# A change to a kernel

A Trainium2 kernel in raw Bass. Each change is traced through the code before it is run; then its result is given, and at the end why.

## The inputs

The reference program's inputs, by name, type and shape:

~~~text
L0_attn_a_x: float32 [4, 2048, 256]
L0_attn_a_Wq: float32 [256, 256]
L0_attn_a_bq: float32 [256]
L0_attn_a_Wk: float32 [256, 256]
L0_attn_a_bk: float32 [256]
L0_attn_a_Wv: float32 [256, 256]
L0_attn_a_bv: float32 [256]
L0_attn_a_Wo: float32 [256, 256]
L0_attn_a_bo: float32 [256]
L0_attn_b_W_KQV: float32 [768, 256]
L0_attn_b_W_O: float32 [256, 256]
L0_ffn_scores: float32 [1024, 8]
L0_ffn_expert_weights: float32 [1024, 2]
L0_ffn_expert_indices: int32 [1024, 2]
L0_ffn_w1: float32 [8, 256, 1024]
L0_ffn_w2: float32 [8, 1024, 256]
L0_ffn_bias: float32 [256]
~~~

## The kernel

This version passes the check below. Parts that the changes do not touch are left out, as marked.

~~~python
from contextlib import ExitStack
import numpy as np
import concourse.bass as bass
from concourse import mybir
F32 = mybir.dt.float32
BF16 = mybir.dt.bfloat16
I32 = mybir.dt.int32
ALU = mybir.AluOpType
ACT = mybir.ActivationFunctionType
AX_X = mybir.AxisListType.X
P = 128
B, L, D = 4, 2048, 256
H, DH = 16, 16
KD = D // P
TT = L // P
QW = 512
NQ = L // QW
E, FF, TOPK = 8, 1024, 2
FT = 1024
NFT = FT // P
NF = FF // P
EPS = 1e-5
MASKED = -1e30
LOWEST = -3.0e38
SLOTS = 4
GROUP = 4
NPART = 6
Q_PARTS = (0, 0, 0, 1, 1, 2)
K_PARTS = (0, 1, 2, 0, 1, 0)
POS = 12
UNITS = sum(4 * (qt + 1) for qt in range(NQ))
BLOCKS = sum(4 * (qt + 1) for qt in range(NQ))
LOADS = 2 * NPART
CONSTS = 16 * 13
BLOCK = [(qt, kb, max(0, P * (kb - 4 * qt))) for qt in reversed(range(NQ)) for kb in range(4 * qt + 4)]
UNIT = [(qb, kc, QW if kc < qt else P * (qb - 4 * qt + 1))
        for qt in reversed(range(NQ)) for qb in range(4 * qt, 4 * qt + 4) for kc in range(qt + 1)]
HI_UNITS = sum(1 for qb, _, _ in UNIT if qb >= TT // 2)
LO, HI = -1, -2
LO_STEP, HI_STEP = 5, 33
FIRST_LO = next(n for n, x in enumerate(BLOCK) if x[0] == 1)
def stream(with_next):
    return [([n] if with_next else []) + ([LO] if n == LO_STEP else []) +
            ([HI] if with_next and n == HI_STEP else []) for n in range(BLOCKS)]
FIRST_STREAM = list(range(UNITS)) + [HI]
ITEMS = UNITS + 2
MBANKS = 3
assert ITEMS % MBANKS == 0
LAST_GROUP = {3: 3, 6: 2, 8: 1, 9: 0}
FIRST_GROUP = {0: 3, 4: 2, 7: 1, 9: 0}
GROUPS = BLOCKS // 4
ROT = 8
PV_LAG = 6
SUM_STEP, TURN_STEP = 4, 7
ACC_STEP = {19: 3, 31: 2, 39: 1}
def steps_of(h):
    return [(0, n) for n in range(ROT, BLOCKS)] + [(1, n) for n in range(ROT)]
def projections():
    seq = [("q", u) for u in range(2 * NQ)] + [("v", t) for t in range(TT // 2)]
    rest = [x for i in range(TT // 2) for x in (("v", TT // 2 + i), ("q", 2 * NQ + i))]
    done = 0
    for i, x in enumerate(rest):
        seq.append(x)
        while done < len(FIRST_STREAM) * (i + 1) // len(rest):
            seq.append(("m", done))
            done += 1
    return seq
PROJECTIONS = projections()
JOBS = [x for x in PROJECTIONS if x[0] != "m"]
def build(nc, x_in, w_a, wo_a, bqk_a, bv_a, bo_a, w_b, wo_b, cos_t, sin_t, q_pos, k_pos, ones_rows,
          ident_in, mask_in, sel_in, e_w, e_idx, w1, w2, fbias, out):
    x_a = nc.dram_tensor("x_after_a", (B * L, D), F32, kind="Internal").ap()
    x_raw = nc.dram_tensor("x_before_ffn", (B * FT, D), F32, kind="Internal").ap()
    with ExitStack() as ctx:
        def sb(name, shape, dt=F32):
            return ctx.enter_context(nc.sbuf_tensor(name, shape, dt))
        def sem(name):
            return ctx.enter_context(nc.semaphore(name))
# ... lines 79 to 83 left out
        v_all = sb("v_all", [P, TT, D])
        v_head = sb("v_head", [P, 2, TT, 2 * DH])
        probs = sb("probs", [P, 8, QW])
        acc_sb = sb("acc_sb", [P, NQ, QW])
        osum = sb("osum", [P, QW])
        wqkv = sb("wqkv", [P, KD, 5 * D])
        wo = sb("wo", [P, KD, D])
# ... lines 91 to 95 left out
        identb = sb("identb", [P, P], BF16)
        mask = sb("mask", [P, QW], BF16)
        early = sb("early", [P, P], BF16)
        sel = sb("sel", [P, 2 * DH])
# ... lines 100 to 106 left out
        rstd = sb("rstd", [P, TT])
        part_max = sb("part_max", [P, TT, NQ])
        negmax = sb("negmax", [P, TT])
        cres = sb("cres", [P, 2, TT // 2])
        cpart = sb("cpart", [P, 2, 3, TT // 2], BF16)
        crow = sb("crow", [3 * TT // 2, 2, P], BF16)
        recip = sb("recip", [P, NQ, 4])
        ewt = sb("ewt", [P, NFT, TOPK])
        eix = sb("eix", [P, NFT, TOPK], I32)
# ... lines 116 to 121 left out
        stacks = stack_f[:, :].bitcast(BF16).rearrange("p (a n) -> p a n", n=L)
        qf, res, rot1, rot2 = (probs[:, 2 * i:2 * i + 2, :] for i in range(4))
        epick = probs[:, 0, 0:E * NFT * TOPK].rearrange("p (e t k) -> p e t k", e=E, t=NFT)
        o_t = acc_sb[:, :, 0:D]
        staged = parts_f[:, 6 * L // 2:6 * L // 2 + TT * D].rearrange("p (t d) -> p t d", d=D)
        w1_sb = stack_f[:, 0:2 * KD * FF].rearrange("p (s k f) -> p s k f", s=2, k=KD)
        w2_sb = stack_f[:, 2 * KD * FF:].rearrange("p (s f d) -> p s f d", s=2, f=NF)
        hid = parts_f[:, 0:2 * NF * QW].rearrange("p (s f n) -> p s f n", s=2, f=NF)
        facc = v_all[:, 0:NFT, :]
        def part(proj, half, i):
            return parts[:, (half * 2 + proj) * 3 + i, :]
        def q_stack(s):
            return stacks[:, 2 * s, :]
        def k_stack(s):
            return stacks[:, 2 * s + 1, :]
        ps_s = ctx.enter_context(nc.psum_tensor("ps_s", [P, 3, QW], F32))
        ps_m = ctx.enter_context(nc.psum_tensor("ps_m", [P, MBANKS, QW], F32))
        ps_acc = ctx.enter_context(nc.psum_tensor("ps_acc", [P, QW], F32))
        ps_o = ctx.enter_context(nc.psum_tensor("ps_o", [P, QW], F32))
        c_ps = [ps_m[:, i, 0:P // 2].bitcast(BF16) for i in range(MBANKS)]
        def ring(i):
            return (ps_s[:, 0, :], ps_s[:, 1, :], ps_s[:, 2, :], ps_acc[:, :])[i % 4]
        def s_bank(j, n):
            return (n + j) % 3, (1, 4, 4)[n] if j == 0 and n < 3 else 3
# ... lines 146 to 149 left out
        xn_in = sem("xn_in")
        x_stored = sem("x_stored")
        ones_in = sem("ones_in")
        q_scaled = sem("q_scaled")
# ... lines 154 to 179 left out
        pv_mm = sem("pv_mm")
        acc_out = sem("acc_out")
        sum_mm = sem("sum_mm")
        sum_out = sem("sum_out")
        o_mm = sem("o_mm")
        recip_out = sem("recip_out")
        o_norm = sem("o_norm")
        stack_free = sem("stack_free")
        ot_mm = sem("ot_mm")
# ... lines 189 to 201 left out
        c_row = (POS + 16 * NPART, 16 * NPART)
        assert H == TT == 4 * NQ
        def upto(per, ly, b16, n, more=0):
            return b16 * per + (per * (ly * B * H + n) + more)
        def item_count(ly, hb, h, at):
            if h is None:
                return upto(ITEMS, ly, hb, 0, at)
            return upto(ITEMS, ly, hb, h, len(FIRST_STREAM) + at)
        def turned(ly, b16, n):
            return b16 + (ly * (B * TT + NFT) + n)
        def item_at(more, n):
            return sum(len(x) for x in stream(more)[:n])
        def freed(ly, b16, kind, i):
            return ((res_out, rotated)[ly] if kind == "q" else v_ready,
                    b16 + (i + 1 if ly and kind == "q" else ly * B * TT + i + 1))
        block = ctx.enter_context(nc.Block())
        @block.sync
        def _(sp):
# ... lines 220 to 225 left out
            def weights(ly):
                w, w_o = ((w_a, wo_a), (w_b, wo_b))[ly]
                n = w.shape[1]
                sp.dma_start(wqkv[:, :, 0:n], w.rearrange("(k p) n -> p k n", p=P)).then_inc(weights_in, 16)
                sp.dma_start(wo[:, :, :], w_o.rearrange("(k p) n -> p k n", p=P)).then_inc(weights_in, 16)
                for s in range(SLOTS):
                    sp.dma_start(k_stack(s)[c_row[ly]:c_row[ly] + 3, :], ones_rows).then_inc(ones_in, 16)
            def load_stack(ly, b16, h):
                s = h % SLOTS
                half, r = h // 8, 16 * (h % 8)
                sp.wait_ge(stack_free, upto(1, ly, b16, h, 1))
                sp.sem_inc(passed, 1)
                if h % 8 == 0:
                    sp.wait_ge(qk_split, upto(1, ly, b16, 8 * half + 8))
                for stack, source, proj in ((q_stack(s), Q_PARTS, 0), (k_stack(s), K_PARTS, 1)):
                    for g, i in enumerate(source):
                        to = prod_row[ly] + 16 * g
                        sp.dma_start(stack[to:to + 16, :], part(proj, half, i)[r:r + 16, :]).then_inc(stack_in[s], 16)
                if ly == 0:
                    sp.dma_start(q_stack(s)[0:POS, :], q_pos[h]).then_inc(stack_in[s], 16)
                    sp.dma_start(k_stack(s)[0:POS, :], k_pos[h]).then_inc(stack_in[s], 16)
            def load_rows(ly, b16, h, g):
                s = h % SLOTS
                first = (TT // 2 * P, 0)[g]
                if g:
                    before = item_count(ly, b16, h, LO_STEP + 1 if h + 1 < H else 0)
                elif h == 0:
                    before = item_count(ly, b16, None, UNITS)
                else:
                    before = item_count(ly, b16, h - 1, HI_STEP + 2)
                sp.wait_ge(item_used, before + 1)
                for i in range(3):
                    row = q_stack(s)[c_row[ly] + i:c_row[ly] + i + 1, first:first + TT // 2 * P]
                    sp.dma_start(row, crow[TT // 2 * i:TT // 2 * (i + 1), g, :]).then_inc(rows_in[g][s], 16)
            def rows_of(x, b, n=TT):
                return x.rearrange("(b t p) d -> p b t d", p=P, t=n)[:, bass.ds(b, 1), :, :]\
                    .rearrange("p o t d -> p (o t) d")
            stored = 32 * B + 16
            def batch(ly, b, last):
                b16 = b * TT
                x_from = (x_in, x_a)[ly]
                for h in range(3):
                    load_stack(ly, b16, h)
                load_rows(ly, b16, 0, 0)
                load_rows(ly, b16, 0, 1)
                sp.wait_ge(x_stored, b * 32 + ly * stored)
                sp.sem_inc(passed, 1)
                sp.dma_start(xb[:, :, :], rows_of(x_from, b)).then_inc(xb_in, 16)
                sp.wait_ge(xn_turned, turned(ly, b16, TT))
                sp.sem_inc(passed, 1)
                if last:
                    sp.dma_start(xn[:, 0:NFT, :], rows_of(x_raw, 0, NFT)).then_inc(xn_in, 16)
                else:
                    sp.dma_start(xn[:, :, :], rows_of(x_from, b + 1)).then_inc(xn_in, 16)
                for h in range(H):
                    if h + 3 < H:
                        load_stack(ly, b16, h + 3)
                    if h + 1 < H:
                        load_rows(ly, b16, h + 1, 0)
                        load_rows(ly, b16, h + 1, 1)
                sp.wait_ge((x_ready, y_added)[ly], upto(1, ly, b16, TT))
                sp.sem_inc(passed, 1)
                sp.dma_start(rows_of(x_raw, b, NFT), xb[:, 0:NFT, :]).then_inc(x_stored, 16)
                sp.wait_ge(x_staged, upto(1, ly, b16, TT))
                sp.sem_inc(passed, 1)
                sp.dma_start(rows_of((x_a, out)[ly], b), staged).then_inc(x_stored, 16)
            for ly in range(2):
                weights(ly)
                sp.dma_start(xn[:, :, :], rows_of((x_in, x_a)[ly], 0)).then_inc(xn_in, 16)
                with sp.Fori(0, B - 1) as b:
                    batch(ly, b, False)
                batch(ly, B - 1, True)
                sp.wait_ge(x_stored, ly * stored + 32 * B)
                sp.dma_start(xb[:, 0:NFT, :], rows_of(x_raw, 0, NFT)).then_inc(xb_in, 16)
                with sp.Fori(0, E // 2) as ep:
                    for s in range(2):
                        sp.wait_ge(fy_mm, ly * E * NFT + ep * 2 * NFT + s * NFT + 1)
                        sp.sem_inc(passed, 1)
                        sp.dma_start(w1_sb[:, s, :, :], w1[bass.ds(2 * ep + s, 1), :, :]
                                     .rearrange("o (k p) f -> p (o k) f", p=P)).then_inc(ew_in[s], 16)
                        sp.dma_start(w2_sb[:, s, :, :], w2[bass.ds(2 * ep + s, 1), :, :]
                                     .rearrange("o (f p) d -> p (o f) d", p=P)).then_inc(ew_in[s], 16)
                sp.wait_ge(ffn_out, (ly + 1) * NFT)
                to = (x_a, out)[ly][0:FT, :].rearrange("(t p) d -> p t d", p=P)
                sp.dma_start(to, xb[:, 0:NFT, :]).then_inc(x_stored, 16)
                sp.wait_ge(x_stored, (ly + 1) * stored)
        @block.gpsimd
        def _(pool):
            pool.memset(v_head[:, :, :, :], 1.0).then_inc(pool_step, 1)
            pool.memset(zeros[:, :], 0.0).then_inc(pool_step, 1)
            pool.wait_ge(pool_step, 2)
            steps = 2
            per_group = 3
            def copy_v_head(slot, h):
                pool.sem_inc(passed, 1)
                pool.tensor_copy(v_head[:, slot, :, 0:DH], v_all[:, :, bass.ds(DH * h, DH)])\
                    .then_inc(v_head_ready, 1)
            def split_max(ly, hb, h, g):
                cols = (slice(TT // 2, TT), slice(0, TT // 2))[g]
                pool.wait_ge(m_ready, upto(2, ly, hb, h, g + 1))
                pool.sem_inc(passed, 1)
                pool.tensor_copy(cpart[:, g, 0, :], negmax[:, cols]).then_inc(pool_step, 1)
                pool.wait_ge(pool_step, upto(2 * per_group, ly, hb, h, steps + g * per_group + 1))
                pool.tensor_tensor(cres[:, g, :], negmax[:, cols], cpart[:, g, 0, :], ALU.subtract)\
                    .then_inc(pool_step, 1)
                pool.wait_ge(pool_step, upto(2 * per_group, ly, hb, h, steps + g * per_group + 2))
                pool.sem_inc(passed, 1)
                pool.tensor_copy(cpart[:, g, 1, :], cres[:, g, :]).then_inc(pool_step, 1)
                pool.wait_ge(pool_step, upto(2 * per_group, ly, hb, h, steps + g * per_group + 3))
                pool.tensor_tensor(cpart[:, g, 2, :], cres[:, g, :], cpart[:, g, 1, :], ALU.subtract)\
                    .then_inc(c_ready, 1)
            def head(ly, hb, h, slot, col_head):
                split_max(ly, hb, h, 0)
                split_max(ly, hb, h, 1)
                copy_v_head(slot, col_head)
            for ly in range(2):
                with pool.Fori(0, B) as b:
                    b16 = b * TT
                    for u in range(4 * NQ):
                        if ly:
                            pool.wait_ge(rotated, b16 + (u + 1))
                            if u >= 2:
# ... lines 348 to 350 left out
                        else:
                            half, proj, n = u // 8, u // 4 % 2, u % 4
                            p2, p3 = (part(proj, half, i)[:, n * QW:(n + 1) * QW] for i in (1, 2))
                            pool.wait_ge(part2_out, upto(1, ly, b16, u + 1))
                            pool.tensor_tensor(p3, res[:, u % 2, :], p2, ALU.subtract).then_inc(qk_split, 1)
                    split_max(ly, b16, 0, 0)
                    pool.wait_ge(v_ready, upto(1, ly, b16, TT))
                    copy_v_head(0, 0)
                    split_max(ly, b16, 0, 1)
                    with pool.Fori(0, (H - 2) // 2) as i:
                        hb = b16 + 2 * i
                        for j in range(2):
                            head(ly, hb, j + 1, (j + 1) % 2, 2 * i + j + 1)
                    head(ly, b16, H - 1, (H - 1) % 2, H - 1)
                    for t in range(TT):
                        pool.wait_ge((x_ready, y_added)[ly], upto(1, ly, b16, t + 1))
                        pool.tensor_tensor(staged[:, t, :], xb[:, t, :], fb_bc[:, :], ALU.add).then_inc(x_staged, 1)
                pool.wait_ge(xb_in, 16 * (ly + 1) * (B + 1))
                done = steps + (ly + 1) * 2 * B * H * per_group
                for t in range(NFT):
                    pool.wait_ge(fy_added, (ly + 1) * E * NFT)
                    pool.tensor_tensor(xb[:, t, :], xb[:, t, :], facc[:, t, :], ALU.add).then_inc(pool_step, 1)
                for t in range(NFT):
                    pool.wait_ge(pool_step, done + t + 1)
                    pool.tensor_tensor(xb[:, t, :], xb[:, t, :], fb_bc[:, :], ALU.add).then_inc(ffn_out, 1)
                steps += NFT
        @block.scalar
        def _(act):
            def turn_out(ly, b16, n):
                for t in range(n):
                    act.wait_ge(xn_turned, turned(ly, b16, t + 1))
                    act.activation(xT[:, :, t * P:(t + 1) * P],
                                   ps_m[:, t % MBANKS, 0:D].rearrange("p (k n) -> p k n", k=KD), ACT.Copy)\
                        .then_inc(xT_ready, 1)
            def std(norm):
                act.wait_ge(var_ready, norm + 1)
                act.activation(sd[:, :], vpe[:, :], ACT.Sqrt).then_inc(sd_ready, 1)
            def acc_evac(ly, hb, h, qt):
                act.wait_ge(pv_mm, upto(GROUPS, ly, hb, h, {3: 4, 2: 7, 1: 9, 0: 10}[qt]))
                if qt == NQ - 1:
                    act.wait_ge(sum_mm, upto(1, ly, hb, h, 0))
                act.activation(acc_sb[:, qt, :], ps_acc[:, :], ACT.Copy).then_inc(acc_out, 1)
            def exp_block(ly, hb, h, j, n, opening):
                qt, kb, q0 = BLOCK[n]
                act.wait_ge(s_mm, upto(BLOCKS, ly, hb, h, n + 1))
                if not opening:
                    act.wait_ge(pv_mm, upto(GROUPS, ly, hb, h, n // 4 - 1))
                act.activation(probs[:, n % 8, 0:QW - q0], ps_s[:, s_bank(j, n)[0], q0:QW], ACT.Exp)\
                    .then_inc(exp_done, 1)
            def head(ly, hb, h, j, more, after):
                for dh, n in steps_of(h):
                    if not dh or more:
                        exp_block(ly, hb, h + dh, (j + dh) % GROUP, n, False)
                    if not dh and n in ACC_STEP:
                        acc_evac(ly, hb, h, ACC_STEP[n])
                    if not more and not dh and n == 28:
                        std(after)
                    if dh and n == SUM_STEP - 1:
                        acc_evac(ly, hb, h, 0)
                    if dh and n == SUM_STEP + 1:
                        act.wait_ge(sum_mm, upto(1, ly, hb, h, 1))
                        act.activation(osum[:, :], ps_o[:, :], ACT.Copy).then_inc(sum_out, 1)
            def place(u, i):
                half, proj, n = u // 8, u // 4 % 2, u % 4
                return part(proj, half, i)[:, n * QW:(n + 1) * QW]
            def part1(ly, b16, u):
                half, proj = u // 8, u // 4 % 2
                if u == 2 * NQ:
                    act.wait_ge(x_stored, b16 * 2 + ly * (32 * B + 16))
                if ly == 0:
                    act.wait_ge(qk_mm, upto(1, ly, b16, u + 1))
                    act.activation(place(u, 0), ring(JOBS.index(("q", u))), ACT.Identity,
                                   bias=bqk[:, proj, half:half + 1]).then_inc(part1_out, 1)
                else:
                    act.wait_ge(roped, b16 + (u + 1))
                    act.activation(place(u, 0), qf[:, u % 2, :], ACT.Copy).then_inc(part1_out, 1)
            def part2(ly, b16, u):
                act.wait_ge(res_out, upto(1, ly, b16, u + 1))
                act.activation(place(u, 1), res[:, u % 2, :], ACT.Copy).then_inc(part2_out, 1)
            act.wait_ge(consts_in, CONSTS)
            act.activation(bqk[:, 0, :], bqk[:, 0, :], ACT.Copy, scale=DH ** -0.5).then_inc(q_scaled, 1)
            for ly in range(2):
                act.wait_ge(weights_in, 32 * (ly + 1))
                for at in ((0,), (0, 3 * D))[ly]:
                    act.activation(wqkv[:, :, at:at + D], wqkv[:, :, at:at + D], ACT.Copy, scale=DH ** -0.5)\
                        .then_inc(q_scaled, 1)
                if ly == 0:
                    act.wait_ge(q_scaled, 1)
                std(ly * (B + 1))
                with act.Fori(0, B) as b:
                    b16 = b * TT
                    turn_out(ly, b16, TT)
                    for kind, i in PROJECTIONS:
                        if kind == "v" and ly:
                            act.wait_ge(v_mm, upto(1, ly, b16, i + 1))
                            act.activation(v_all[:, i, :], ring(2 * JOBS.index((kind, i)))[:, 0:D], ACT.Copy)\
                                .then_inc(v_ready, 1)
                        if kind == "q":
                            if i % (2 * NQ) >= ly:
                                part1(ly, b16, i - ly)
                            if i % (2 * NQ) >= ly + 1:
                                part2(ly, b16, i - ly - 1)
                            if i % (2 * NQ) == 2 * NQ - 1:
                                for k in range(i - ly + 1, i + 1):
                                    part2(ly, b16, k - 1)
                                    part1(ly, b16, k)
                                part2(ly, b16, i)
                    for n in range(ROT):
                        exp_block(ly, b16, 0, 0, n, True)
                    with act.Fori(0, H // GROUP - 1) as i:
                        hb = b16 + GROUP * i
                        for j in range(GROUP):
                            head(ly, hb, j, j, True, None)
                    for j in range(GROUP):
                        h = H - GROUP + j
                        head(ly, b16, h, j, h + 1 < H, b + (ly * (B + 1) + 1))
                    for t in range(TT):
                        act.wait_ge(ot_mm, upto(1, ly, b16, t + 1))
                        if t >= 4:
                            act.wait_ge(y_mm, upto(1, ly, b16, t - 3))
                        act.activation(o_t[:, t % 4, :], ps_m[:, t % MBANKS, 0:D], ACT.Copy).then_inc(ot_out, 1)
                turn_out(ly, B * TT, NFT)
                with act.Fori(0, E // 2) as ep:
                    for s in range(2):
                        for n in range(2):
                            step = ep * 4 + (ly * E * 2 + 2 * s + n)
                            act.wait_ge(fy_mm, step * 4 + NFT + 1 - 4)
                            for f in range(NF):
                                act.wait_ge(h_mm, step * NF + f + 1)
                                act.activation(hid[:, n, f, :], ring(f), ACT.Gelu).then_inc(gelu_out, 1)
        @block.tensor
        def _(pe):
            pe.wait_ge(consts_in, CONSTS)
            pe.wait_ge(pool_step, 2)
            pe.sem_inc(stack_free, SLOTS)
            def turn_xn(ly, b16, n):
                for t in range(n):
                    pe.wait_ge(xn_ready, b16 + (ly * (B + 1) * TT + t + 1))
                    if t >= MBANKS:
                        pe.wait_ge(xT_ready, turned(ly, b16, t - MBANKS + 1))
                    for k in range(KD):
                        mm = pe.transpose(ps_m[:, t % MBANKS, k * P:(k + 1) * P], xn[:, t, k * P:(k + 1) * P],
                                          identf[:, :])
                    mm.then_inc(xn_turned, 1)
            def project(ly, b16, job):
                kind, i = JOBS[job]
                back = (4, 2)[ly]
                if job >= back:
                    pe.wait_ge(*freed(ly, b16, *JOBS[job - back]))
                if kind == "v":
                    to = ring(job * (1, 2)[ly])
                    for k in range(KD):
                        mm = pe.matmul(to[:, 0:D], xT[:, k, i * P:(i + 1) * P], wqkv[:, k, 2 * D:3 * D],
                                       start=(k == 0), stop=(k == KD - 1))
                    mm.then_inc(v_mm, 1)
                    return
                half, proj, n = i // 8, i // 4 % 2, i % 4
                if half == proj == 0:
                    pe.wait_ge(xT_ready, turned(ly, b16, 4 * n + 4))
                outs = ((job, proj * D),) if ly == 0 else ((2 * job, proj * D), (2 * job + 1, (3 + proj) * D))
                for bank, at in outs:
                    at += half * P
                    for k in range(KD):
                        mm = pe.matmul(ring(bank), wqkv[:, k, at:at + P], xT[:, k, n * QW:(n + 1) * QW],
                                       start=(k == 0), stop=(k == KD - 1))
                mm.then_inc(qk_mm, 1)
            def item(ly, hb, h, at, what, slot):
                before = item_count(ly, hb, h, at)
                bank = (len(FIRST_STREAM) * (h is not None) + at) % MBANKS
                nxt = 0 if h is None else h + 1
                if what in (LO, HI):
                    g, of = (1, h) if what == LO else (0, nxt)
# ... lines 523 to 526 left out
                    pe.transpose(c_ps[bank][0:3 * TT // 2, :], cpart[:, g, :, :].rearrange("p i t -> p (i t)"),
                                 identb[:, :]).then_inc(item_mm, 1)
                    return
                qb, kc, w = UNIT[what]
                rows = c_row[ly]
                if what == 0:
                    pe.wait_ge(stack_in[slot], stack_count(ly, hb, nxt, slot))
                pe.matmul(ps_m[:, bank, 0:w], q_stack(slot)[0:rows, qb * P:(qb + 1) * P],
                          k_stack(slot)[0:rows, kc * QW:kc * QW + w], start=True, stop=True).then_inc(item_mm, 1)
            def stack_count(ly, hb, h, slot):
                per_a, per_b = 16 * (LOADS + 2), 16 * LOADS
                per = (per_a, per_b)[ly]
                before = per_a * B * (H // SLOTS) if ly else 0
                return hb * (per // SLOTS) + (before + per // SLOTS * (h - slot) + per)
            def rows_count(ly, hb, h, slot):
                per = 16 * 3
                return hb * (per // SLOTS) + per // SLOTS * (ly * B * H + h - slot + SLOTS)
            def scores(ly, hb, h, n, slot, opening):
                qt, kb, q0 = BLOCK[n]
                rows = c_row[ly] + 3
                bank, back = s_bank(slot, n)
                if n == 0:
                    pe.wait_ge(rows_in[0][slot], rows_count(ly, hb, h, slot))
                if n == FIRST_LO:
                    pe.wait_ge(rows_in[1][slot], rows_count(ly, hb, h, slot))
                if not opening or n >= 3:
                    pe.wait_ge(exp_done, upto(BLOCKS, ly, hb, h, n - back + 1))
                mm = pe.matmul(ps_s[:, bank, q0:QW], k_stack(slot)[0:rows, kb * P:(kb + 1) * P],
                               q_stack(slot)[0:rows, qt * QW + q0:(qt + 1) * QW], start=True, stop=True)
                if kb >= 4 * qt:
                    mm = pe.matmul(ps_s[:, bank, q0:q0 + P], identb[:, :], early[:, :], start=False, stop=True,
                                   skip_group_check=True)
                mm.then_inc(s_mm, 1)
            def times_v(ly, hb, h, g, slot):
                fresh = g in FIRST_GROUP
                if fresh:
                    pe.wait_ge(acc_out, upto(NQ, ly, hb, h, NQ - 1 - FIRST_GROUP[g]))
                if g == GROUPS - 1:
                    pe.matmul(ps_acc[:, :], zeros[0:P // 2, :], q_stack(slot)[0:P // 2, 0:QW], start=True, stop=False,
                              skip_group_check=True).then_inc(stack_free, 1)
                    fresh = False
                pe.wait_ge(exp_done, upto(BLOCKS, ly, hb, h, 4 * g + 4))
                if g == 0:
                    pe.wait_ge(v_head_ready, upto(1, ly, hb, h, 1))
                for r in range(4):
                    n = 4 * g + r
                    qt, kb, q0 = BLOCK[n]
                    mm = pe.matmul(ps_acc[32 * r:32 * r + 32, q0:QW], v_head[:, slot % 2, kb, :],
                                   probs[:, n % 8, 0:QW - q0], start=fresh, stop=g in LAST_GROUP,
                                   skip_group_check=True)
                mm.then_inc(pv_mm, 1)
            def sum_up(ly, hb, h):
                pe.wait_ge(acc_out, upto(NQ, ly, hb, h, NQ))
                pe.wait_ge(o_norm, upto(1, ly, hb, h, 0))
                for qt in range(NQ):
                    mm = pe.matmul(ps_o[32 * qt:32 * qt + 32, :], sel[:, :], acc_sb[:, qt, :], start=True, stop=True)
                mm.then_inc(sum_mm, 1)
            def turn_sum(ly, hb, h):
                pe.wait_ge(sum_out, upto(1, ly, hb, h, 1))
                for c in range(4):
                    mm = pe.transpose(ps_o[:, c * P:(c + 1) * P], osum[:, c * P:(c + 1) * P], identf[:, :])
                mm.then_inc(o_mm, 1)
            def one_block(ly, hb, h, n, slot, more, opening):
                scores(ly, hb, h, n, slot, opening)
                at = item_at(more, n)
                for what in stream(more)[n]:
                    item(ly, hb, h, at, what, (slot + 1) % SLOTS)
                    at += 1
                if n >= PV_LAG and (n - PV_LAG) % 4 == 0:
                    times_v(ly, hb, h, (n - PV_LAG) // 4, slot)
            def head(ly, hb, h, slot, more, more2):
                for dh, n in steps_of(h):
                    if not dh:
                        one_block(ly, hb, h, n, slot, more, False)
                        continue
                    if more:
                        one_block(ly, hb, h + 1, n, (slot + 1) % SLOTS, more2, False)
                    if 4 * (GROUPS - 1) + PV_LAG - BLOCKS == n:
                        times_v(ly, hb, h, GROUPS - 1, slot)
                    if n == SUM_STEP:
                        sum_up(ly, hb, h)
                    if n == TURN_STEP:
                        turn_sum(ly, hb, h)
            for ly in range(2):
                pe.wait_ge(weights_in, 32 * (ly + 1))
                pe.wait_ge(q_scaled, (2, 4)[ly])
                pe.wait_ge(ones_in, 16 * SLOTS * (ly + 1))
                with pe.Fori(0, B) as b:
                    b16 = b * TT
                    turn_xn(ly, b16, TT)
                    job = 0
                    for kind, i in PROJECTIONS:
                        if kind == "m":
                            item(ly, b16, None, i, FIRST_STREAM[i], 0)
                        else:
                            project(ly, b16, job)
                            job += 1
                    pe.wait_ge(v_ready, upto(1, ly, b16, TT))
                    pe.wait_ge(*freed(ly, b16, "q", 4 * NQ - 1))
                    for n in range(ROT):
                        one_block(ly, b16, 0, n, 0, True, True)
                    with pe.Fori(0, H // GROUP - 1) as i:
                        hb = b16 + GROUP * i
                        for j in range(GROUP):
                            head(ly, hb, j, j, True, True)
                    for j in range(GROUP):
                        h = H - GROUP + j
                        head(ly, b16, h, j, h + 1 < H, h + 2 < H)
                    pe.wait_ge(o_norm, upto(1, ly, b16, H))
                    for t in range(TT + 2):
                        if t < TT:
                            if t >= MBANKS:
                                pe.wait_ge(ot_out, upto(1, ly, b16, t - MBANKS + 1))
                            for k in range(KD):
                                mm = pe.transpose(ps_m[:, t % MBANKS, k * P:(k + 1) * P], oh[:, t, k * P:(k + 1) * P],
                                                  identf[:, :])
                            mm.then_inc(ot_mm, 1)
                        if t >= 2:
                            pe.wait_ge(ot_out, upto(1, ly, b16, t - 1))
                            if t - 2 >= 4:
                                pe.wait_ge(y_added, upto(1, ly, b16, t - 5))
                            for k in range(KD):
                                mm = pe.matmul(ring(t - 2)[:, 0:D], o_t[:, (t - 2) % 4, k * P:(k + 1) * P],
                                               wo[:, k, :], start=(k == 0), stop=(k == KD - 1))
                            mm.then_inc(y_mm, 1)
                    pe.wait_ge(y_added, upto(1, ly, b16, TT))
                turn_xn(ly, B * TT, NFT)
                pe.wait_ge(xT_ready, turned(ly, B * TT, NFT))
                if ly == 0:
                    pe.sem_inc(fy_mm, NFT + 1)
                with pe.Fori(0, E // 2) as ep:
                    for s in range(2):
                        pe.wait_ge(ew_in[s], 32 * (ly * (E // 2) + ep + 1))
                        for n in range(2):
                            step = ep * 4 + (ly * E * 2 + 2 * s + n)
                            for f in range(NF):
                                if f >= 4:
                                    pe.wait_ge(gelu_out, step * NF + f - 3)
                                for k in range(KD):
                                    mm = pe.matmul(ring(f), w1_sb[:, s, k, f * P:(f + 1) * P],
                                                   xT[:, k, n * QW:(n + 1) * QW], start=(k == 0), stop=(k == KD - 1))
                                mm.then_inc(h_mm, 1)
                            pe.wait_ge(gelu_out, step * NF + NF)
                            for t in range(4):
                                if t >= 2:
                                    pe.wait_ge(fy_added, step * 4 + t - 1)
                                for f in range(NF):
                                    mm = pe.matmul(ps_m[:, t % 2, 0:D], hid[:, n, f, t * P:(t + 1) * P],
                                                   w2_sb[:, s, f, :], start=(f == 0), stop=(f == NF - 1))
                                mm.then_inc(fy_mm, 1)
                            pe.wait_ge(fy_added, step * 4 + 4)
        @block.vector
        def _(dve):
# ... lines 680 to 691 left out
            def norm(nth):
                def base(k):
                    return nth * ln_steps + (setup_steps + k)
                dve.wait_ge(xn_in, nth * 16 + 16)
                for t in range(TT):
                    mm = dve.bn_stats(stats[:, t, :], xn[:, t, :])
                mm.then_inc(dve_step, 1)
                dve.wait_ge(dve_step, base(1))
                dve.sem_inc(passed, 1)
                for t in range(TT):
                    mm = dve.bn_aggr(mv[:, t, :], stats[:, t, :])
                mm.then_inc(dve_step, 1)
                dve.wait_ge(dve_step, base(2))
                dve.tensor_scalar_add(vpe[:, :], mv[:, :, 1], EPS).then_inc(var_ready, 1)
# ... lines 706 to 719 left out
            def use_item(ly, hb, h, at, what):
# ... lines 721 to 728 left out
                if kc == qb // 4:
                    dve.sem_inc(passed, 1)
                    dve.tensor_tensor_reduce(ps_m[:, bank, 0:w], ps_m[:, bank, 0:w], mask[:, QW - w:QW], 1.0, LOWEST,
                                             ALU.add, ALU.max, part_max[:, qb, kc:kc + 1]).then_inc(item_used, 1)
                else:
# ... lines 734 to 740 left out
            def beside(ly, hb, h, more, n):
                at = item_at(more, n)
                for what in stream(more)[n]:
                    use_item(ly, hb, h, at, what)
                    at += 1
            def normalise(ly, hb, h, col):
                o = ps_o[:, :].rearrange("p (c q d) -> p q c d", c=4, q=NQ)
                dve.wait_ge(o_mm, upto(1, ly, hb, h, 1))
                dve.reciprocal(recip[:, :, :], o[:, :, :, DH]).then_inc(recip_out, 1)
                dve.wait_ge(recip_out, upto(1, ly, hb, h, 1))
                dve.tensor_tensor(oh[:, :, bass.ds(col, DH)].rearrange("p (q c) d -> p q c d", c=4), o[:, :, :, 0:DH],
                                  recip[:, :, :].rearrange("p q (c o) -> p q c o", o=1).broadcast_to([P, NQ, 4, DH]),
                                  ALU.mult).then_inc(o_norm, 1)
            def head(ly, hb, h, more, more2, col, nth):
                if not more:
                    for n in range(ROT, BLOCKS):
                        beside(ly, hb, h, more, n)
                    norm(nth)
                for dh, n in steps_of(h):
                    if dh and more:
                        beside(ly, hb, h + 1, more2, n)
                    if not dh and more:
                        beside(ly, hb, h, more, n)
                normalise(ly, hb, h, col)
            def rotate(b16, u):
                n = u % 4
                cols = slice(n * QW, (n + 1) * QW)
                job = JOBS.index(("q", u))
                dve.wait_ge(qk_mm, upto(1, 1, b16, u + 1))
                if u >= 2:
                    dve.wait_ge(roped, b16 + (u - 1))
                dve.tensor_tensor(rot1[:, u % 2, :], ring(2 * job), cosb[:, cols], ALU.mult)
                dve.tensor_tensor(rot2[:, u % 2, :], ring(2 * job + 1), sinb[:, cols], ALU.mult).then_inc(rotated, 1)
            def place(u, i):
                half, proj, n = u // 8, u // 4 % 2, u % 4
                return part(proj, half, i)[:, n * QW:(n + 1) * QW]
            def rest(ly, b16, u):
                half, proj = u // 8, u // 4 % 2
                dve.wait_ge(part1_out, upto(1, ly, b16, u + 1))
                if u >= 2:
                    dve.wait_ge(qk_split, upto(1, ly, b16, u - 1))
                if ly == 0:
                    dve.scalar_tensor_tensor(out=res[:, u % 2, :], in0=ring(JOBS.index(("q", u))),
                                             scalar=bqk[:, proj, half:half + 1], in1=place(u, 0),
                                             op0=ALU.add, op1=ALU.subtract).then_inc(res_out, 1)
                else:
                    dve.tensor_tensor(res[:, u % 2, :], qf[:, u % 2, :], place(u, 0), ALU.subtract)\
                        .then_inc(res_out, 1)
            def part3(b16, u):
                dve.wait_ge(part2_out, upto(1, 1, b16, u + 1))
                dve.tensor_tensor(place(u, 2), res[:, u % 2, :], place(u, 1), ALU.subtract).then_inc(qk_split, 1)
            for ly in range(2):
# ... lines 793 to 834 left out
                with dve.Fori(0, E // 2) as ep:
                    for s in range(2):
                        for n in range(2):
                            step = ep * 4 + (ly * E * 2 + 2 * s + n)
                            for t in range(4):
                                tile = 4 * n + t
                                dve.wait_ge(fy_mm, step * 4 + t + NFT + 2)
                                dve.scalar_tensor_tensor(out=facc[:, tile, :], in0=ps_m[:, t % 2, 0:D],
                                                         scalar=wtok[:, bass.ds(2 * ep + s, 1), tile],
                                                         in1=facc[:, tile, :], op0=ALU.mult, op1=ALU.add)\
                                    .then_inc(fy_added, 1)
def kernel(**inputs):
# ... lines 847 to 867 left out
    for _ in range(3):
        s = rest.astype(bf)
        cut.append(s.astype(np.float32))
        rest = (rest - cut[-1]).astype(np.float32)
    q_pos = np.zeros((H, POS, L), np.float32)
# ... lines 873 to 880 left out
    r, c = np.arange(P)[:, None], np.arange(P)[None, :]
    mask = np.zeros((P, QW), np.float32)
    mask[:, QW - P:] = np.where(c > r, MASKED, 0.0)
    early = np.where(r > c, MASKED, 0.0)
    sel = np.zeros((P, 2 * DH), np.float32)
# ... lines 886 to 888 left out
    def rows(v):
        return np.ascontiguousarray(np.broadcast_to(v[None, :], (P, D)))
# ... lines 891 to 900 left out
    for name, a in arrays.items():
        a = np.ascontiguousarray(a)
        maps[name + "_dram"] = a
        aps[name] = nc.dram_tensor(name + "_dram", a.shape, mybir.dt.from_np(a.dtype), kind="ExternalInput").ap()
    aps["ident_in"] = (aps.pop("ident_f"), aps.pop("ident_b"))
    aps["mask_in"] = (aps.pop("late_keys"), aps.pop("early_queries"))
    aps["out"] = nc.dram_tensor("out_dram", (B * L, D), F32, kind="ExternalOutput").ap()
# ... lines 908 to 911 left out
~~~

## The check

Each version is built for the chip and then run in the instruction-level simulator with its race detector on. The run must end, and the outputs must be finite and agree with the reference within bounds. A version can fail by a data race, a semaphore race, a deadlock, NaN or inf, wrong values, a read of memory that it has not written, or a refusal by the build. The simulator fills memory that was never written with NaN and refuses most reads of bytes that still belong to an earlier tile. The race detector takes semaphore waits and drains, with what follows from them, as order. Queue order serves between TensorE's matmuls and transposes, except in the row-tile case below; on another engine it does not order a compute instruction's write after an earlier compute instruction's read, whatever the distance. It also counts as data races, when nothing orders them, two engines on one PSUM bank and 32-partition quadrant, reads included; two matmuls from different row tiles of one tiling mode into one bank and quadrant; and two Pool instructions in which different Q7 cores both read or both write the same 16 partitions, the cores being counted from each operand's start partition. A wait on an engine's compute instruction covers its earlier compute instructions. Most reads of SBUF or PSUM bytes last written under another tensor's name are refused, padding included.

## Change 1, to the kernel above

~~~diff
--- before.py
+++ after.py
@@ -268,7 +268,7 @@
                     load_stack(ly, b16, h)
                 load_rows(ly, b16, 0, 0)
                 load_rows(ly, b16, 0, 1)
-                sp.wait_ge(x_stored, b * 32 + ly * stored)
+                sp.wait_ge(x_stored, b * 32 + (ly * stored + 1))
                 sp.sem_inc(passed, 1)
                 sp.dma_start(xb[:, :, :], rows_of(x_from, b)).then_inc(xb_in, 16)
                 sp.wait_ge(xn_turned, turned(ly, b16, TT))
@@ -295,7 +295,7 @@
                 with sp.Fori(0, B - 1) as b:
                     batch(ly, b, False)
                 batch(ly, B - 1, True)
-                sp.wait_ge(x_stored, ly * stored + 32 * B)
+                sp.wait_ge(x_stored, ly * stored + 32 * B + 1)
                 sp.dma_start(xb[:, 0:NFT, :], rows_of(x_raw, 0, NFT)).then_inc(xb_in, 16)
                 with sp.Fori(0, E // 2) as ep:
                     for s in range(2):
@@ -308,7 +308,7 @@
                 sp.wait_ge(ffn_out, (ly + 1) * NFT)
                 to = (x_a, out)[ly][0:FT, :].rearrange("(t p) d -> p t d", p=P)
                 sp.dma_start(to, xb[:, 0:NFT, :]).then_inc(x_stored, 16)
-                sp.wait_ge(x_stored, (ly + 1) * stored)
+                sp.wait_ge(x_stored, (ly + 1) * stored + 1)
         @block.gpsimd
         def _(pool):
             pool.memset(v_head[:, :, :, :], 1.0).then_inc(pool_step, 1)
@@ -388,7 +388,7 @@
             def acc_evac(ly, hb, h, qt):
                 act.wait_ge(pv_mm, upto(GROUPS, ly, hb, h, {3: 4, 2: 7, 1: 9, 0: 10}[qt]))
                 if qt == NQ - 1:
-                    act.wait_ge(sum_mm, upto(1, ly, hb, h, 0))
+                    act.wait_ge(sum_mm, upto(1, ly, hb, h, 1))
                 act.activation(acc_sb[:, qt, :], ps_acc[:, :], ACT.Copy).then_inc(acc_out, 1)
             def exp_block(ly, hb, h, j, n, opening):
                 qt, kb, q0 = BLOCK[n]
@@ -408,7 +408,7 @@
                     if dh and n == SUM_STEP - 1:
                         acc_evac(ly, hb, h, 0)
                     if dh and n == SUM_STEP + 1:
-                        act.wait_ge(sum_mm, upto(1, ly, hb, h, 1))
+                        act.wait_ge(sum_mm, upto(1, ly, hb, h, 2))
                         act.activation(osum[:, :], ps_o[:, :], ACT.Copy).then_inc(sum_out, 1)
             def place(u, i):
                 half, proj, n = u // 8, u // 4 % 2, u % 4
@@ -416,7 +416,7 @@
             def part1(ly, b16, u):
                 half, proj = u // 8, u // 4 % 2
                 if u == 2 * NQ:
-                    act.wait_ge(x_stored, b16 * 2 + ly * (32 * B + 16))
+                    act.wait_ge(x_stored, b16 * 2 + (ly * (32 * B + 16) + 1))
                 if ly == 0:
                     act.wait_ge(qk_mm, upto(1, ly, b16, u + 1))
                     act.activation(place(u, 0), ring(JOBS.index(("q", u))), ACT.Identity,
@@ -483,6 +483,8 @@
             pe.wait_ge(consts_in, CONSTS)
             pe.wait_ge(pool_step, 2)
             pe.sem_inc(stack_free, SLOTS)
+            for done in (acc_out, sum_mm, o_norm, x_stored):
+                pe.sem_inc(done, 1)
             def turn_xn(ly, b16, n):
                 for t in range(n):
                     pe.wait_ge(xn_ready, b16 + (ly * (B + 1) * TT + t + 1))
@@ -560,7 +562,7 @@
             def times_v(ly, hb, h, g, slot):
                 fresh = g in FIRST_GROUP
                 if fresh:
-                    pe.wait_ge(acc_out, upto(NQ, ly, hb, h, NQ - 1 - FIRST_GROUP[g]))
+                    pe.wait_ge(acc_out, upto(NQ, ly, hb, h, NQ - FIRST_GROUP[g]))
                 if g == GROUPS - 1:
                     pe.matmul(ps_acc[:, :], zeros[0:P // 2, :], q_stack(slot)[0:P // 2, 0:QW], start=True, stop=False,
                               skip_group_check=True).then_inc(stack_free, 1)
@@ -568,16 +570,20 @@
                 pe.wait_ge(exp_done, upto(BLOCKS, ly, hb, h, 4 * g + 4))
                 if g == 0:
                     pe.wait_ge(v_head_ready, upto(1, ly, hb, h, 1))
-                for r in range(4):
+                pieces = [(r, r, BLOCK[4 * g + r][2], QW) for r in range(4)]
+                if g in LAST_GROUP:
+                    pieces[0] = (0, 0, 0, QW - P)
+                    pieces.append((0, 3, QW - P, QW))
+                for r, tile, lo, hi in pieces:
                     n = 4 * g + r
-                    qt, kb, q0 = BLOCK[n]
-                    mm = pe.matmul(ps_acc[32 * r:32 * r + 32, q0:QW], v_head[:, slot % 2, kb, :],
-                                   probs[:, n % 8, 0:QW - q0], start=fresh, stop=g in LAST_GROUP,
+                    _, kb, q0 = BLOCK[n]
+                    mm = pe.matmul(ps_acc[32 * tile:32 * tile + 32, lo:hi], v_head[:, slot % 2, kb, :],
+                                   probs[:, n % 8, lo - q0:hi - q0], start=fresh, stop=g in LAST_GROUP,
                                    skip_group_check=True)
                 mm.then_inc(pv_mm, 1)
             def sum_up(ly, hb, h):
-                pe.wait_ge(acc_out, upto(NQ, ly, hb, h, NQ))
-                pe.wait_ge(o_norm, upto(1, ly, hb, h, 0))
+                pe.wait_ge(acc_out, upto(NQ, ly, hb, h, NQ + 1))
+                pe.wait_ge(o_norm, upto(1, ly, hb, h, 1))
                 for qt in range(NQ):
                     mm = pe.matmul(ps_o[32 * qt:32 * qt + 32, :], sel[:, :], acc_sb[:, qt, :], start=True, stop=True)
                 mm.then_inc(sum_mm, 1)
@@ -632,7 +638,7 @@
                     for j in range(GROUP):
                         h = H - GROUP + j
                         head(ly, b16, h, j, h + 1 < H, h + 2 < H)
-                    pe.wait_ge(o_norm, upto(1, ly, b16, H))
+                    pe.wait_ge(o_norm, upto(1, ly, b16, H, 1))
                     for t in range(TT + 2):
                         if t < TT:
                             if t >= MBANKS:
~~~

### Trace

1. The hunks, in order.
 - SP `batch`: the wait on `x_stored` before `xb` is loaded rises by 1.
 - SP layer end: two waits on `x_stored` rise by 1 (before the feed-forward load of `xb`, and at the end of the layer).
 - ACT `acc_evac`: the wait on `sum_mm` rises from `h` to `h + 1` (guards `acc_sb`).
 - ACT `head`: the wait on `sum_mm` before the read of `ps_o` rises by 1.
 - ACT `part1`: the wait on `x_stored` rises by 1 (guards the `parts` bytes under `staged`).
 - PE start: `sem_inc` by 1 of `acc_out`, `sum_mm`, `o_norm`, `x_stored`.
 - PE `times_v`: the wait on `acc_out` rises by 1; in the groups of `LAST_GROUP` the first block's matmul is split, and its last 128 columns go to column tile 3 of `ps_acc`.
 - PE `sum_up` and batch end: waits on `acc_out` and `o_norm` rise by 1.

2. `acc_out`. Does every wait keep its meaning? PE adds 1 at the start, and ACT adds 1 per `acc_evac`, four per head. The wait in `times_v` for head 0 is `NQ - FIRST_GROUP[g]`: g=0 gives 1, g=4 gives 2, g=7 gives 3, g=9 gives 4. Less the initial 1, this means 0, 1, 2 and 3 evacuations, which is what `NQ - 1 - FIRST_GROUP[g]` asked before. In a middle head, number 50, g=0 asks 201, which is 1 plus 200. `sum_up` asks `NQ + 1`, so 5 in head 0: all four evacuations. Only ACT's own increments can lift the count past 1, and the first comes after `act.wait_ge(pv_mm, ...4)`, which PE raises after its `sem_inc`. The value 1 therefore has one source.

3. `sum_mm`. PE adds 1 at the start and 1 per `sum_up`. `acc_evac` of qt=3 asks `upto(1, ly, hb, h, 1)`: head 0 asks 1, head 1 asks 2, head 127 of a layer asks 128. That is the sums of all earlier heads, so `acc_sb` is not overwritten before `sum_up` has read it. The copy to `osum` asks 2 in head 0, which is the initial 1 and head 0's sum. Could head 0's wait for 1 be met by head 0's own sum? That sum follows PE's wait for `acc_out` 5, which needs this same evacuation. It cannot.

4. `o_norm`. PE adds 1, and DVE adds 1 per `normalise`. `sum_up` asks `h + 1`, the normalisations of all earlier heads, before `ps_o` is written again. Head 0 asks 1 and PE has already given it. The batch end asks `upto(1, ly, b16, H, 1)`: 17 in batch 0, being 1 + 16. DVE's first increment follows `o_mm`, raised by PE long after the `sem_inc`.

5. `x_stored`. SP's DMAs add 16 each: two per batch, one per feed-forward. With `stored` = 32*4+16 = 144, batch 0 of layer 0 asks 1, batch 1 asks 33, batch 3 asks 97. The feed-forward asks 129, the layer end 145, the first batch of layer 1 again 145, and the last wait 289. The totals then reached are 1+0, 1+32, 1+96, 1+128, 1+144 and 1+288. Each wait still needs all of its DMAs in full.

6. Can that mixed semaphore be met by the wrong increments? A DMA semaphore counts per-engine completions, so 33 with two stores in flight needs 1 + 16 + 16; no third store is issued before SP has passed 33 in the next batch. PE's `sem_inc` is the only way to reach 1 at first, because the first store waits for `x_ready`, long after SP itself has waited for 1. ACT's wait in `part1` is 32b+1 at u=8, and batch b's stores depend on ACT's later work. Every increment is therefore ordered with these waits.

7. One rule bears on step 6: the Trainium skill's page on DMA bandwidth and descriptors advises a dedicated semaphore that is 0 at its first DMA use, with waits at multiples of 16. `x_stored` is 1 at its first store. The same page gives the mechanism as per-engine additions of +1, and an initial 1 with all waits at 16m+1 keeps the full count required. Whether the builder refuses the mix is not stated there, so it stays a risk.

8. Deadlock at the start? PE's `sem_inc` follows `consts_in` and `pool_step` >= 2. SP reaches its wait for `x_stored` 1 only after `load_stack`, which already waits for `stack_free` from the line above, `pe.sem_inc(stack_free, SLOTS)`. Pool's two memsets wait for nothing printed. The constant loads lie in lines left out on SP, but PE needed them before as well. No new cycle arises.

9. The split matmul. Groups 3, 6, 8 and 9 hold the diagonal blocks. In group 3, n = 12..15, kb = 12..15, so q0 = 0, 128, 256, 384. Pieces are (0,0,0,384), (1,1,128,512), (2,2,256,512), (3,3,384,512), (0,3,384,512). For r=0, q0 is 0, so the reads are `probs[:, n % 8, 0:384]` and `[384:512]`, both inside the 512 columns ACT wrote for that block. Group 8 has kb = 4..7 at qt=1, and its offsets are again 0 to 384.

10. Are the bits set under the new piece? In quadrant 3, group 0 (4, 7) wrote all 512 columns with `start=fresh`, since its q0 is 0. In group 9 the matmul on `zeros` writes 128 partitions by 512 columns with `start=True`, and `fresh` becomes False before the pieces. So in every last group both writes to tile 3 add. The new piece has `start=False` and clears nothing. Columns 384:512 of quadrant 0 keep the earlier groups' sum, or zero in group 9.

11. Does the result keep its value? `sum_up` multiplies by `sel`, contracting all 128 partitions. Its filling lines are left out, but blocks are spread over tiles by r, so the passing result already needs all four quadrants added with equal weight. Moving 128 columns from tile 0 to tile 3 leaves that sum unchanged but for rounding. The denominator columns of `v_head` move with the data.

12. Order and legality. Two matmuls now write quadrant 3, columns 384:512, in a row. Both contract 128 rows, so they share one row tile, and matmuls complete in program order; no bank conflict between row tiles arises. The output starts at partition 96, a legal column tile. The `stop=True` before a further accumulation passes through `skip_group_check=True`; the mask matmul in `scores` likewise adds after a stopped matmul.

13. `mm.then_inc(pv_mm, 1)` now hangs on the fifth piece, the last in issue order. `acc_evac` and the reuse of `probs` by `exp_block` wait on that count, so the extra read of `probs[:, n % 8, 384:512]` is covered too.

14. Left out: parts of item, kernel, norm and use_item and other lines. No printed wait on the four semaphores lacks its shift: SP has three on `x_stored`, ACT one on `x_stored` and two on `sum_mm`, PE two on `acc_out` and two on `o_norm`.

15. Weighing. All shifts match the single initial increment, and the split preserves the sum. The riskiest new access is the extra accumulation into quadrant 3, closed by the full-width `start` writes of groups 0, 4 and 7 and the zero matmul in group 9. The remaining doubt is the compute increment on a DMA semaphore. The forecast is a pass.

Verdict before the run: it passes the check (chance of passing: 83 in 100).

### Result

The version passed the check.

## Why change 1 passed

A near version deadlocked:

~~~text
DeadlockException: Deadlock detected!
simulate(): machine quiescent with 7 timeline(s) still parked — deadlock:
  Core 0: PE waits for ACT, ACT waits for PE.
  The program has branches, so an instruction said to be still to come may never run.
  Core 0: PE is stuck at I-7844 (EventSemaphore, just before kernel.py:580): acc_out (Sem145) is 1 and must be >= 2. ACT I-2906 (Activation, kernel.py:392) would add 1, but ACT is stuck at it; 63 more instructions would add to it.
[cut]
~~~

From that version to this one:

~~~diff
--- before.py
+++ after.py
@@ -389,5 +389,5 @@
                 act.wait_ge(pv_mm, upto(GROUPS, ly, hb, h, {3: 4, 2: 7, 1: 9, 0: 10}[qt]))
                 if qt == NQ - 1:
-                    act.wait_ge(sum_mm, upto(1, ly, hb, h, 2))
+                    act.wait_ge(sum_mm, upto(1, ly, hb, h, 1))
                 act.activation(acc_sb[:, qt, :], ps_acc[:, :], ACT.Copy).then_inc(acc_out, 1)
             def exp_block(ly, hb, h, j, n, opening):
@@ -409,5 +409,5 @@
                         acc_evac(ly, hb, h, 0)
                     if dh and n == SUM_STEP + 1:
-                        act.wait_ge(sum_mm, upto(1, ly, hb, h, 1))
+                        act.wait_ge(sum_mm, upto(1, ly, hb, h, 2))
                         act.activation(osum[:, :], ps_o[:, :], ACT.Copy).then_inc(sum_out, 1)
             def place(u, i):
~~~

The place most easily broken is the shifted wait in `acc_evac`. With `pe.sem_inc(done, 1)`, `sum_mm` equals 1 plus the sums done. The qt=3 evacuation must ask for the sums of earlier heads only, and `upto(1, ly, hb, h, 1)` does so: head 0 asks 1, which PE has already given.

The near version asked `upto(1, ly, hb, h, 2)` there, so head 0 needed 2, its own sum. That sum follows `pe.wait_ge(acc_out, upto(NQ, ly, hb, h, NQ + 1))`, which needs this very evacuation. The message shows it: ACT is stuck at the activation that would raise `acc_out`, and PE at `acc_out` is 1 and must be >= 2. That matches head 0, g=4, where `NQ - FIRST_GROUP[g]` is 2, before the sum is issued. The rule is plain wait arithmetic in the code, confirmed by the message.

The near version also asked only 1 before copying `ps_o` to `osum`, a wait that by itself does not hold head 0 for its own sum; ACT meets the evacuation's wait for 2 earlier in its stream and deadlocks there, so that copy is not run. Here the copy asks 2.

The split matmul holds because groups 0, 4 and 7 start quadrant 3 over all 512 columns, and in group 9 the `zeros` matmul does.

On a chip. No chip run of this version is shown, and a pass in the simulator leaves that open.

The trace in hindsight. The forecast was right. Step 3 decided it: head 0's evacuation asks 1, its `osum` copy asks 2, and the sum depends on that evacuation. This is the cycle the near version fell into.

One slip in step 3: "head 127 of a layer asks 128". A layer has B*H = 64 heads, so its last is 63; 127 is the last head of both layers together, and only layer 1 asks 128.

Recounted, the other numbers hold: 201 for head 50, the `x_stored` waits 1, 33, 97, 129, 145 and 289, and the piece columns.

The doubt of step 7, a compute increment on a DMA semaphore, is settled for build and simulator only. Step 11 rested partly on the unprinted filling of `sel`, step 8 on unprinted constant loads; the pass settles both in simulation.

To carry over. When an initial increment shifts a semaphore, recompute every wait for the first head, and check that no wait asks for a count that only an instruction behind the waiter's own increment can supply.
